# Graph-attention layer: setup pipelined by group of four row tiles, split-fp16 products for every column chunk, and the residual spread over DVE, ACT and Pool

A Trainium2 kernel in raw Bass, reviewed for correctness before it was run.

## The reference

~~~python
import numpy as np
import jax
import jax.numpy as jnp
def _softmax(x, axis=-1):
    return jax.nn.softmax(x, axis=axis)
def _gelu(x):
    return jax.nn.gelu(x, approximate=True)
def _silu(x):
    return jax.nn.silu(x)
def _sigmoid(x):
    return jax.nn.sigmoid(x)
def _layernorm(x, axis=-1, eps=1e-05):
    m = jnp.mean(x, axis=axis, keepdims=True)
    v = jnp.var(x, axis=axis, keepdims=True)
    return (x - m) / jnp.sqrt(v + eps)
def _scatter_add(tgt, idx, src, axis=0):
    return tgt.at[idx].add(src)
def _segment_sum(src, seg, n):
    return jax.ops.segment_sum(src, seg, n)
kernel_name = 'mk_adj_resnorm_d1_adj_r2_6e13eb'
def setup_inputs(seed: int=0):
    np.random.seed(seed)
    _w = jnp.asarray
    def _rec_inputs():
        import jax
        import jax.numpy as jnp
        _gk = jax.random.key(seed)
        x = -0.0002928 + 1 * jax.random.normal(jax.random.fold_in(_gk, 1), (4096, 256), jnp.float32)
        _a = jax.random.bernoulli(jax.random.fold_in(_gk, 2), 0.000976562, (4096, 4096))
        _a = jnp.logical_or(_a, jnp.swapaxes(_a, -1, -2))
        _a = jnp.logical_or(_a, jnp.eye(4096, dtype=bool))
        adj = _a.astype(jnp.int32)
        return (x, adj)
    x, adj = _rec_inputs()
    def _L0_gnn_setup():
        import jax, jax.numpy as jnp
        import numpy as np
        N = 4096
        IN_F = 256
        OUT_F = 256
        ALPHA = 0.2
        NEG_INF = -9000000000000000.0
        key = jax.random.key(seed)
        k1, k2, k3, k4, k5 = jax.random.split(key, 5)
        x = jax.random.normal(k1, (N, IN_F), dtype=jnp.float32)
        adj = jax.random.randint(k2, (N, N), 0, 2, dtype=jnp.int32)
        W = jax.random.normal(k3, (OUT_F, IN_F), dtype=jnp.float32) / np.sqrt(IN_F)
        a1 = jax.random.normal(k4, (OUT_F,), dtype=jnp.float32) / np.sqrt(2 * OUT_F)
        a2 = jax.random.normal(k5, (OUT_F,), dtype=jnp.float32) / np.sqrt(2 * OUT_F)
        return {'x': x, 'adj': adj, 'W': W, 'a1': a1, 'a2': a2}
    _L0_gnn_all = _L0_gnn_setup()
    _L0_gnn_in = {k: v for k, v in _L0_gnn_all.items() if k in ('W', 'a1', 'a2')}
    del _L0_gnn_all
    return {'x': x, 'adj': adj, 'L0_gnn_W': _L0_gnn_in['W'], 'L0_gnn_a1': _L0_gnn_in['a1'], 'L0_gnn_a2': _L0_gnn_in['a2']}
def reference(x, adj, L0_gnn_W, L0_gnn_a1, L0_gnn_a2):
    import jax
    import jax.numpy as jnp
    def _L0_gnn_ref(x, adj, W, a1, a2):
        import jax, jax.numpy as jnp
        import numpy as np
        N = 4096
        IN_F = 256
        OUT_F = 256
        ALPHA = 0.2
        NEG_INF = -9000000000000000.0
        h = x @ W.T
        src = h @ a1
        dst = h @ a2
        e = jax.nn.leaky_relu(src[:, None] + dst[None, :], negative_slope=ALPHA)
        e = jnp.where(adj == 0, jnp.float32(NEG_INF), e)
        attention = jax.nn.softmax(e, axis=1)
        h_prime = attention @ h
        return h_prime
    x = _layernorm(x + _L0_gnn_ref(x, adj, L0_gnn_W, L0_gnn_a1, L0_gnn_a2), axis=-1)
    return x
_drawn_inputs = setup_inputs
def setup_inputs(seed=0):
    import zlib
    import numpy as np
    out = dict(_drawn_inputs(seed))
    spreads = {}
    factors = {}
    for name, (base, spread) in spreads.items():
        noise = np.random.default_rng([zlib.crc32(name.encode()), seed]).standard_normal(out[name].shape)
        drawn = base * np.exp(spread * noise) if base else spread * noise
        out[name] = jnp.asarray(drawn.astype(out[name].dtype))
    for name, factor in factors.items():
        out[name] = (out[name] * factor).astype(out[name].dtype)
    return out
~~~

## The kernel before

This version passed the check below.

~~~python
import concourse.bass as bass
from concourse import mybir
from contextlib import ExitStack
fp32 = mybir.dt.float32
fp16 = mybir.dt.float16
bf16 = mybir.dt.bfloat16
i32 = mybir.dt.int32
ALU = mybir.AluOpType
ACT = mybir.ActivationFunctionType
AX = mybir.AxisListType
P = 128
ALPHA = 0.2
R = 4.0
BIG = 2.0 ** 62
SHIFT = 10.0
EPS = 1e-5
HTOP = 2.0 ** 14
BANK = 512
PERIOD = 6
def gat_layer(nc, x, adj, W, a1, a2, out):
    N, F = x.shape
    NT = N // P
    KB = F // P
    NH = 2
    HC = N // NH
    NC = 4
    CC = N // NC
    CB = CC // P
    RC = 3
    HG = CC // F
    NG = NT // HG
    NS = NC - 1
    LOOPS = (NT - 3) // PERIOD
    PEELED = range(LOOPS * PERIOD + 1, NT)
    adj_v = adj.rearrange("(t p) (h c) -> t p h c", p=P, h=NH)
    x_v = x.rearrange("(t p) f -> p t f", p=P)
    out_v = out.rearrange("(t p) f -> t p f", p=P)
    ctx = ExitStack()
    with ctx:
        def sb(name, shape, dt):
            return ctx.enter_context(nc.sbuf_tensor(name, shape, dt))
        def sem(name):
            return ctx.enter_context(nc.semaphore(name))
        x_sb = sb("x_sb", [P, NT, F], fp32)
        h_hi = sb("h_hi", [P, NT, F], fp16)
        h_lo = sb("h_lo", [P, NT, F], fp16)
        h_full = sb("h_full", [P, CB, F], fp32)
        d_row = sb("d_row", [P, N], fp32)
        s_col = sb("s_col", [P, NT], fp32)
        ident = sb("ident", [P, P], fp32)
        ones = sb("ones", [P, P], fp32)
        half = sb("half", [P, 1], fp32)
        w_sb = sb("w_sb", [P, KB, F], fp32)
        wT = sb("wT", [P, KB, F], fp32)
        a12 = sb("a12", [P, KB, 2], fp32)
        w12 = sb("w12", [P, KB, 2], fp32)
        d_col = sb("d_col", [P, NT], fp32)
        xT = sb("xT", [P, KB, N], fp32)
        mags = sb("mags", [P, NG + 1], fp32)
        mag2 = sb("mag2", [P, 2], fp32)
        top2 = sb("top2", [P, 2], fp32)
        bound = sb("bound", [P, 1], fp32)
        pow2 = sb("pow2", [P, 1], fp32)
        rpow2 = sb("rpow2", [P, 1], fp32)
        sigma = sb("sigma", [P, 1], fp32)
        adj_sb = sb("adj_sb", [P, 2 * NH, HC], i32)
        w = sb("w", [P, 2, N], fp32)
        half_ring = RC * CC // 2
        e_full = xT[:, 0, 0:CC]
        e_hi = xT[:, 0, CC:CC + half_ring].bitcast(fp16).rearrange("p (r c) -> p r c", r=RC)
        e_lo = xT[:, 1, 0:half_ring].bitcast(fp16).rearrange("p (r c) -> p r c", r=RC)
        wmax = sb("wmax", [P, 2, NH], fp32)
        negmax = sb("negmax", [P, 2], fp32)
        den = sb("den", [P, 3, NH], fp32)
        dsum = sb("dsum", [P, 2], fp32)
        rden = sb("rden", [P, 2], fp32)
        y = sb("y", [P, 2, F], fp32)
        stats = sb("stats", [P, 2, 6], fp32)
        mv = sb("mv", [P, 2, 2], fp32)
        veps = sb("veps", [P, 2], fp32)
        rstd = sb("rstd", [P, 2], fp32)
        o_sb = sb("o_sb", [P, 2, F], fp32)
        diag = w[:, 1, :].rearrange("p (t q) -> p t q", t=NT)
        tp = [ctx.enter_context(nc.psum_tensor(f"tp{r}", [P, CC], fp32)) for r in range(RC)]
        acc = [ctx.enter_context(nc.psum_tensor(f"acc{r}", [P, BANK], fp32)) for r in range(2)]
        w_in = sem("w_in")
        a_in = sem("a_in")
        x_in = [sem(f"x_in{g}") for g in range(NG)]
        consts = sem("consts")
        const_step = sem("const_step")
        wT_ready = sem("wT_ready")
        wT_copied = sem("wT_copied")
        w12_ready = sem("w12_ready")
        w12_copied = sem("w12_copied")
        xT_ready = sem("xT_ready")
        xT_even = sem("xT_even")
        xT_odd = sem("xT_odd")
        sd_ready = sem("sd_ready")
        sd_copied = sem("sd_copied")
        diag_done = sem("diag_done")
        drow_ready = sem("drow_ready")
        drow_copied = sem("drow_copied")
        mag_step = sem("mag_step")
        mag_ready = sem("mag_ready")
        top_ready = sem("top_ready")
        sigma_ready = sem("sigma_ready")
        h_ready = sem("h_ready")
        hhi_done = sem("hhi_done")
        hlo_done = sem("hlo_done")
        adj_in = [sem(f"adj_in{r}") for r in range(2 * NH)]
        u_done = sem("u_done")
        relu_done = sem("relu_done")
        v_done = sem("v_done")
        negmax_done = sem("negmax_done")
        exp_done = sem("exp_done")
        tp_done = sem("tp_done")
        hi_done = sem("hi_done")
        lo_done = sem("lo_done")
        prod_done = sem("prod_done")
        dve_step = sem("dve_step")
        y_done = sem("y_done")
        mv_done = sem("mv_done")
        veps_done = sem("veps_done")
        rstd_done = sem("rstd_done")
        norm_done = sem("norm_done")
        stored = [sem(f"stored{r}") for r in range(2)]
        block = ctx.enter_context(nc.Block())
        @block.sync
        def _(sp):
            sp.dma_start(w_sb[:], W.rearrange("(b p) k -> p b k", p=P)).then_inc(w_in, 16)
            with nc.allow_non_contiguous_dma(reason="2 x 256 numbers"):
                sp.dma_start(a12[:, :, 0], a1.rearrange("(b p) -> p b", p=P)).then_inc(a_in, 16)
                sp.dma_start(a12[:, :, 1], a2.rearrange("(b p) -> p b", p=P)).then_inc(a_in, 16)
            for g in range(NG):
                ts = slice(g * HG, (g + 1) * HG)
                sp.dma_start(x_sb[:, ts, :], x_v[:, ts, :]).then_inc(x_in[g], 16)
            def load(i, c, ring_used=True):
                for h in range(NH):
                    if ring_used:
                        sp.wait_ge(v_done, NH * PERIOD * i + NH * (c - 2) + h + 1)
                    r = NH * (c % 2) + h
                    sp.dma_start(adj_sb[:, r, :], adj_v[PERIOD * i + c, :, h, :]).then_inc(adj_in[r], 16)
            def store(i, c):
                sp.wait_ge(norm_done, PERIOD * i + c + 1)
                sp.dma_start(out_v[PERIOD * i + c, :, :], o_sb[:, c % 2, :]).then_inc(stored[c % 2], 16)
            load(0, 0, False)
            load(0, 1, False)
            load(0, 2)
            load(0, 3)
            with sp.Fori(0, LOOPS) as i:
                for c in range(1, PERIOD + 1):
                    load(i, c + 3)
                    store(i, c - 1)
            for t in PEELED:
                if t + 3 < NT:
                    load(0, t + 3)
                store(0, t - 1)
            store(0, NT - 1)
            for r in range(2):
                sp.wait_ge(stored[r], 16 * (NT // 2))
        @block.gpsimd
        def _(pool):
            nc.gpsimd.memset(ident[:], 0.0).then_inc(const_step, 1)
            pool.wait_ge(const_step, 1)
            nc.gpsimd.affine_select(out=ident[:], in_=ident[:], compare_op=ALU.not_equal, fill=1.0, base=0,
                                    pattern=[[-1, P]], channel_multiplier=1).then_inc(consts, 1)
            nc.gpsimd.memset(ones[:], 1.0).then_inc(consts, 1)
            nc.gpsimd.memset(half[:], -0.5).then_inc(consts, 1)
            pool.wait_ge(mag_ready, 1)
            nc.gpsimd.partition_all_reduce(top2[:], mag2[:], P, bass.bass_isa.ReduceOp.max).then_inc(top_ready, 1)
            def normalise(i, c, ring_used=True):
                r = c % 2
                pool.wait_ge(mv_done, PERIOD * i + c + 1)
                nc.gpsimd.nop(nofuse=True)
                nc.gpsimd.tensor_scalar(veps[:, r:r + 1], mv[:, r, 1:2], 1.0, EPS,
                                        ALU.mult, ALU.add).then_inc(veps_done, 1)
                pool.wait_ge(veps_done, PERIOD * i + c + 1)
                nc.gpsimd.tensor_tensor(rstd[:, r:r + 1], veps[:, r:r + 1], half[:],
                                        ALU.pow).then_inc(rstd_done, 1)
                pool.wait_ge(rstd_done, PERIOD * i + c + 1)
                if ring_used:
                    pool.wait_ge(stored[r], 16 * (PERIOD // 2) * i + 16 * (c // 2))
                nc.gpsimd.nop(nofuse=True)
                nc.gpsimd.tensor_scalar(o_sb[:, r, :], y[:, r, :], mv[:, r, 0:1], rstd[:, r:r + 1],
                                        ALU.subtract, ALU.mult).then_inc(norm_done, 1)
            for t in range(2):
                normalise(0, t, False)
            with pool.Fori(0, LOOPS) as i:
                for c in range(2, PERIOD + 2):
                    normalise(i, c)
            for t in range(LOOPS * PERIOD + 2, NT):
                normalise(0, t)
        @block.scalar
        def _(act):
            for g in range(1, NG, 2):
                act.wait_ge(xT_ready, g + 1)
                nc.scalar.copy(xT[:, :, g * HG * P:(g + 1) * HG * P],
                               tp[g % RC][:].rearrange("p (b n) -> p b n", b=KB)).then_inc(xT_odd, 1)
            for c in range(NC):
                act.wait_ge(drow_ready, c + 1)
                nc.scalar.activation(d_row[:, c * CC:(c + 1) * CC], tp[(NG + c) % RC][:], ACT.Copy,
                                     scale=(1 - ALPHA) / BIG).then_inc(drow_copied, 1)
            def relu(i, c, h, ring_used=True):
                if ring_used:
                    act.wait_ge(tp_done, NC * PERIOD * i + NC * (c - 2) + 2 * h + 2)
                    nc.scalar.nop(nofuse=True)
                nc.scalar.activation(w[:, c % 2, h * HC:(h + 1) * HC], d_row[:, h * HC:(h + 1) * HC], ACT.Relu,
                                     bias=s_col[:, bass.ds(PERIOD * i + c, 1)], scale=R).then_inc(relu_done, 1)
            def expo(i, c, h, ring_used=True):
                if h == 0:
                    act.wait_ge(negmax_done, PERIOD * i + c + 1)
                    if ring_used:
                        act.wait_ge(y_done, PERIOD * i + c - 2)
                v = w[:, c % 2, h * HC:(h + 1) * HC]
                nc.scalar.activation(v, v, ACT.Exp, bias=negmax[:, c % 2:c % 2 + 1], scale=BIG / R,
                                     accum_out=den[:, c % 3, h:h + 1]).then_inc(exp_done, 1)
            def high(i, c, k, ring_used=True):
                act.wait_ge(tp_done, NC * PERIOD * i + NC * c + k + 1)
                r = (NC * c + k) % RC
                if k == NC - 1:
                    if ring_used:
                        act.wait_ge(prod_done, NC * PERIOD * i + NC * c)
                    nc.scalar.copy(e_full, tp[r][:]).then_inc(hi_done, 1)
                else:
                    if ring_used:
                        act.wait_ge(prod_done, NC * PERIOD * i + NC * c + k - RC + 1)
                    nc.scalar.copy(e_hi[:, r, :], tp[r][:]).then_inc(hi_done, 1)
            act.wait_ge(drow_copied, NC)
            act.wait_ge(sd_copied, 2)
            relu(0, 0, 0, False)
            relu(0, 0, 1, False)
            relu(0, 1, 0, False)
            relu(0, 1, 1, False)
            act.wait_ge(sigma_ready, 1)
            for g in range(NG):
                act.wait_ge(h_ready, g + 1)
                nc.scalar.activation(h_hi[:, g * HG:(g + 1) * HG, :],
                                     tp[(NG + NC + g) % RC][:].rearrange("p (t f) -> p t f", t=HG),
                                     ACT.Copy, scale=sigma[:, 0:1]).then_inc(hhi_done, 1)
                if g == 2:
                    expo(0, 0, 0, False)
                if g == 4:
                    expo(0, 0, 1, False)
            def tile(i, c):
                t = c if type(i) is int else None
                high(i, c, 0, t != 0)
                if t is None or t + 2 < NT:
                    relu(i, c + 2, 0)
                high(i, c, 1, t != 0)
                if t is None or t + 1 < NT:
                    expo(i, c + 1, 0, t is None or t >= 2)
                high(i, c, 2, t != 0)
                if t is None or t + 1 < NT:
                    expo(i, c + 1, 1)
                high(i, c, 3, t != 0)
                if t is None or t + 2 < NT:
                    relu(i, c + 2, 1)
            tile(0, 0)
            tile(0, 1)
            for t in range(2, PERIOD + 1):
                tile(0, t)
            with act.Fori(1, LOOPS) as i:
                for c in range(1, PERIOD + 1):
                    tile(i, c)
            for t in PEELED:
                tile(0, t)
        @block.vector
        def _(dve):
            dve.wait_ge(wT_ready, 1)
            nc.vector.tensor_copy(wT[:], tp[0][:, 0:KB * F].rearrange("p (b f) -> p b f", b=KB)
                                  ).then_inc(wT_copied, 1)
            dve.wait_ge(w12_ready, 1)
            nc.vector.tensor_copy(w12[:], acc[0][:, 0:2 * KB].rearrange("p (b f) -> p b f", b=KB)
                                  ).then_inc(w12_copied, 1)
            for g in range(NG):
                dve.wait_ge(x_in[g], 16)
                nc.vector.tensor_reduce(mags[:, g:g + 1], x_sb[:, g * HG:(g + 1) * HG, :], AX.XY, ALU.max,
                                        apply_absolute_value=True).then_inc(mag_step, 1)
                if g % 2 == 0:
                    dve.wait_ge(xT_ready, g + 1)
                    nc.vector.tensor_copy(xT[:, :, g * HG * P:(g + 1) * HG * P],
                                          tp[g % RC][:].rearrange("p (b n) -> p b n", b=KB)
                                          ).then_inc(xT_even, 1)
            dve.wait_ge(sd_ready, 1)
            sd = acc[1][:, 0:2 * NT].rearrange("p (t k) -> p t k", k=2)
            nc.vector.tensor_copy(d_col[:], sd[:, :, 1]).then_inc(sd_copied, 1)
            nc.vector.tensor_scalar(s_col[:], sd[:, :, 0], R * (1 - ALPHA) / BIG, None, ALU.mult
                                    ).then_inc(sd_copied, 1)
            dve.wait_ge(sd_copied, 1)
            dve.wait_ge(consts, 3)
            nc.vector.tensor_tensor(diag, ident[:].unsqueeze(1).broadcast_to([P, NT, P]),
                                    d_col[:].unsqueeze(2).broadcast_to([P, NT, P]), ALU.mult
                                    ).then_inc(diag_done, 1)
            nc.vector.tensor_reduce(mag2[:, 1:2], w_sb[:], AX.XY, ALU.max,
                                    apply_absolute_value=True).then_inc(mag_step, 1)
            dve.wait_ge(mag_step, NG + 1)
            nc.vector.tensor_reduce(mag2[:, 0:1], mags[:, 0:NG], AX.X, ALU.max).then_inc(mag_ready, 1)
            dve.wait_ge(top_ready, 1)
            nc.vector.tensor_scalar(bound[:], top2[:, 0:1], top2[:, 1:2], float(F), ALU.mult, ALU.mult
                                    ).then_inc(mag_step, 1)
            dve.wait_ge(mag_step, NG + 2)
            nc.vector.tensor_scalar(rpow2[:], bound[:], 1e-30, None, ALU.max).then_inc(mag_step, 1)
            dve.wait_ge(mag_step, NG + 3)
            nc.vector.tensor_scalar(pow2[:].bitcast(i32), rpow2[:].bitcast(i32), 0x7F800000, None,
                                    ALU.bitwise_and).then_inc(mag_step, 1)
            dve.wait_ge(mag_step, NG + 4)
            nc.vector.reciprocal(rpow2[:], pow2[:]).then_inc(mag_step, 1)
            dve.wait_ge(mag_step, NG + 5)
            nc.vector.tensor_scalar(sigma[:], rpow2[:], HTOP, None, ALU.mult).then_inc(sigma_ready, 1)
            def edges(i, c, h):
                r = NH * (c % 2) + h
                dve.wait_ge(adj_in[r], 16 * (PERIOD // 2) * i + 16 * (c // 2 + 1))
                nc.vector.scalar_tensor_tensor(
                    out=adj_sb[:, r, :].bitcast(fp32), in0=adj_sb[:, r, :], scalar=0.0,
                    in1=d_row[:, h * HC:(h + 1) * HC], op0=ALU.is_equal, op1=ALU.subtract).then_inc(u_done, 1)
            def scores(i, c, h):
                r = NH * (c % 2) + h
                dve.wait_ge(u_done, NH * PERIOD * i + NH * c + h + 1)
                dve.wait_ge(relu_done, NH * PERIOD * i + NH * c + h + 1)
                if h:
                    dve.wait_ge(v_done, NH * PERIOD * i + NH * c + h)
                nc.vector.nop(nofuse=True)
                v = w[:, c % 2, h * HC:(h + 1) * HC]
                nc.vector.tensor_tensor_reduce(
                    out=v, in0=v, in1=adj_sb[:, r, :].bitcast(fp32), scale=1.0,
                    scalar=(wmax[:, c % 2, h - 1:h] if h else -3e38), op0=ALU.subtract, op1=ALU.max,
                    accum_out=wmax[:, c % 2, h:h + 1]).then_inc(v_done, 1)
            def row_max(i, c, ring_used=True):
                dve.wait_ge(v_done, NH * PERIOD * i + NH * (c + 1))
                if ring_used:
                    dve.wait_ge(exp_done, NH * PERIOD * i + NH * (c - 1))
                nc.vector.tensor_scalar(negmax[:, c % 2:c % 2 + 1], wmax[:, c % 2, NH - 1:NH], -BIG / R, SHIFT,
                                        ALU.mult, ALU.add).then_inc(negmax_done, 1)
            def low(i, c, k):
                dve.wait_ge(hi_done, NC * PERIOD * i + NC * c + k + 1)
                r = (NC * c + k) % RC
                nc.vector.tensor_tensor(e_lo[:, r, :], tp[r][:], e_hi[:, r, :], ALU.subtract
                                        ).then_inc(lo_done, 1)
            def residual(i, c, ring_used=True):
                r = c % 2
                step = 3 * PERIOD * i + 3 * c
                dve.wait_ge(prod_done, NC * PERIOD * i + NC * (c + 1))
                nc.vector.tensor_scalar(dsum[:, r:r + 1], den[:, c % 3, 0:1], den[:, c % 3, 1:2], sigma[:, 0:1],
                                        ALU.add, ALU.mult).then_inc(dve_step, 1)
                dve.wait_ge(dve_step, step + 1)
                nc.vector.reciprocal(rden[:, r:r + 1], dsum[:, r:r + 1]).then_inc(dve_step, 1)
                dve.wait_ge(dve_step, step + 2)
                if ring_used:
                    dve.wait_ge(norm_done, PERIOD * i + c - 1)
                nc.vector.scalar_tensor_tensor(
                    out=y[:, r, :], in0=acc[r][:, 0:F], scalar=rden[:, r:r + 1],
                    in1=x_sb[:, bass.ds(PERIOD * i + c, 1), :].rearrange("p t f -> p (t f)"),
                    op0=ALU.mult, op1=ALU.add).then_inc(y_done, 1)
                dve.wait_ge(y_done, PERIOD * i + c + 1)
                nc.vector.bn_stats(stats[:, r, :], y[:, r, :]).then_inc(dve_step, 1)
                dve.wait_ge(dve_step, step + 3)
                nc.vector.nop(nofuse=True)
                nc.vector.bn_aggr(mv[:, r, :], stats[:, r, :]).then_inc(mv_done, 1)
            dve.wait_ge(drow_copied, NC)
            edges(0, 0, 0)
            edges(0, 0, 1)
            scores(0, 0, 0)
            scores(0, 0, 1)
            row_max(0, 0, False)
            edges(0, 1, 0)
            scores(0, 1, 0)
            edges(0, 1, 1)
            for g in range(NG):
                dve.wait_ge(hhi_done, g + 1)
                hp = tp[(NG + NC + g) % RC][:].rearrange("p (t f) -> p t f", t=HG)
                if (g + 1) * HG > NS * CB:
                    b0 = g * HG - NS * CB
                    nc.vector.tensor_scalar(h_full[:, b0:b0 + HG, :], hp, sigma[:, 0:1], None, ALU.mult)
                nc.vector.scalar_tensor_tensor(
                    out=h_lo[:, g * HG:(g + 1) * HG, :], in0=hp, scalar=sigma[:, 0:1],
                    in1=h_hi[:, g * HG:(g + 1) * HG, :], op0=ALU.mult, op1=ALU.subtract).then_inc(hlo_done, 1)
            def tile(i, c):
                t = c if type(i) is int else None
                low(i, c, 0)
                if t is None or t + 1 < NT:
                    scores(i, c + 1, 1)
                    row_max(i, c + 1, t is None or t >= 1)
                low(i, c, 1)
                if t is None or t + 2 < NT:
                    edges(i, c + 2, 0)
                    scores(i, c + 2, 0)
                low(i, c, 2)
                if t != 0:
                    residual(i, c - 1, t is None or t >= 3)
                if t is None or t + 2 < NT:
                    edges(i, c + 2, 1)
            for t in range(PERIOD + 1):
                tile(0, t)
            with dve.Fori(1, LOOPS) as i:
                for c in range(1, PERIOD + 1):
                    tile(i, c)
            for t in PEELED:
                tile(0, t)
            residual(0, NT - 1)
        @block.tensor
        def _(pe):
            pe.wait_ge(consts, 3)
            pe.wait_ge(w_in, 16)
            pe.wait_ge(a_in, 32)
            for b in range(KB):
                for fb in range(KB):
                    last = nc.tensor.transpose(tp[0][:, b * F + fb * P:b * F + (fb + 1) * P],
                                               w_sb[:, fb, b * P:(b + 1) * P], ident[:])
            last.then_inc(wT_ready, 1)
            for b in range(KB):
                for fb in range(KB):
                    last = nc.tensor.matmul(acc[0][:, 2 * b:2 * b + 2], w_sb[:, fb, b * P:(b + 1) * P],
                                            a12[:, fb, :], start=(fb == 0), stop=(fb == KB - 1))
            last.then_inc(w12_ready, 1)
            pe.wait_ge(wT_copied, 1)
            for g in range(NG):
                pe.wait_ge(x_in[g], 16)
                if g >= RC:
                    before = g - RC
                    pe.wait_ge(xT_odd if before % 2 else xT_even, before // 2 + 1)
                for b in range(KB):
                    for u in range(HG):
                        last = nc.tensor.transpose(tp[g % RC][:, (b * HG + u) * P:(b * HG + u + 1) * P],
                                                   x_sb[:, g * HG + u, b * P:(b + 1) * P], ident[:])
                last.then_inc(xT_ready, 1)
            pe.wait_ge(w12_copied, 1)
            pe.wait_ge(xT_even, NG // 2)
            pe.wait_ge(xT_odd, NG // 2)
            for t in range(NT):
                for b in range(KB):
                    last = nc.tensor.matmul(acc[1][:, 2 * t:2 * t + 2], xT[:, b, t * P:(t + 1) * P],
                                            w12[:, b, :], start=(b == 0), stop=(b == KB - 1))
            last.then_inc(sd_ready, 1)
            pe.wait_ge(diag_done, 1)
            for c in range(NC):
                if c >= RC:
                    pe.wait_ge(drow_copied, c - RC + 1)
                for q in range(CC // BANK):
                    lo = c * CC + q * BANK
                    last = nc.tensor.matmul(tp[(NG + c) % RC][:, q * BANK:(q + 1) * BANK], ones[:],
                                            w[:, 1, lo:lo + BANK], start=True, stop=True)
                last.then_inc(drow_ready, 1)
            pe.wait_ge(drow_copied, NC)
            for g in range(NG):
                if g >= RC:
                    pe.wait_ge(hlo_done, g - RC + 1)
                for u in range(HG):
                    t = g * HG + u
                    for b in range(KB):
                        last = nc.tensor.matmul(tp[(NG + NC + g) % RC][:, u * F:(u + 1) * F],
                                                xT[:, b, t * P:(t + 1) * P], wT[:, b, :],
                                                start=(b == 0), stop=(b == KB - 1))
                last.then_inc(h_ready, 1)
            def flip(i, c, k, ring_used=True):
                if k % 2 == 0:
                    pe.wait_ge(exp_done, NH * PERIOD * i + NH * c + k // 2 + 1)
                if ring_used:
                    if (k - RC) % NC == NC - 1:
                        pe.wait_ge(hi_done, NC * PERIOD * i + NC * c + k - RC + 1)
                    else:
                        tiles, kk = (k - RC) // NC, (k - RC) % NC
                        pe.wait_ge(lo_done, NS * PERIOD * i + NS * (c + tiles) + kk + 1)
                r = (NC * c + k) % RC
                for b in range(CB):
                    j = k * CB + b
                    last = nc.tensor.transpose(tp[r][:, b * P:(b + 1) * P], w[:, c % 2, j * P:(j + 1) * P], ident[:])
                last.then_inc(tp_done, 1)
            def product(i, c, k, ring_used=True):
                r = (NC * c + k) % RC
                sums = acc[c % 2][:, 0:F]
                if k == 0 and ring_used:
                    pe.wait_ge(y_done, PERIOD * i + c - 1)
                if k < NS:
                    pe.wait_ge(lo_done, NS * PERIOD * i + NS * c + k + 1)
                    for b in range(CB):
                        j = k * CB + b
                        hi = e_hi[:, r, b * P:(b + 1) * P]
                        nc.tensor.matmul(sums, hi, h_hi[:, j, :], start=(j == 0), stop=False)
                        nc.tensor.matmul(sums, hi, h_lo[:, j, :], start=False, stop=False)
                        last = nc.tensor.matmul(sums, e_lo[:, r, b * P:(b + 1) * P], h_hi[:, j, :],
                                                start=False, stop=False)
                else:
                    pe.wait_ge(hi_done, NC * PERIOD * i + NC * c + k + 1)
                    for b in range(CB):
                        last = nc.tensor.matmul(sums, e_full[:, b * P:(b + 1) * P], h_full[:, b, :],
                                                start=False, stop=(b == CB - 1))
                last.then_inc(prod_done, 1)
            def tile(i, c):
                t = c if type(i) is int else None
                for k in range(NC):
                    if k + 2 < NC:
                        flip(i, c, k + 2, t != 0 or k + 2 >= RC)
                    elif t is None or t + 1 < NT:
                        flip(i, c + 1, k + 2 - NC)
                    product(i, c, k, t is None or t >= 2)
            pe.wait_ge(hlo_done, NG)
            flip(0, 0, 0, False)
            flip(0, 0, 1, False)
            for t in range(PERIOD + 1):
                tile(0, t)
            with pe.Fori(1, LOOPS) as i:
                for c in range(1, PERIOD + 1):
                    tile(i, c)
            for t in PEELED:
                tile(0, t)
_INS = ['x', 'adj', 'L0_gnn_W', 'L0_gnn_a1', 'L0_gnn_a2']
def kernel(**inputs):
    import numpy as _np
    import concourse.bacc as _bacc
    from concourse import mybir as _mybir
    from concourse.bass_utils import run_bass_kernel_spmd as _run
    nc = _bacc.Bacc("TRN2", target_bir_lowering=False, num_devices=1)
    arrays, args = {}, []
    for name in _INS:
        a = _np.ascontiguousarray(inputs[name])
        arrays[f"in_{name}_dram"] = a
        args.append(nc.dram_tensor(f"in_{name}_dram", a.shape, _mybir.dt.from_np(a.dtype), kind="ExternalInput").ap())
    shape = inputs['x'].shape
    out = nc.dram_tensor("out_0_dram", shape, _mybir.dt.float32, kind="ExternalOutput").ap()
    gat_layer(nc, *args, out)
    r = _run(nc, [arrays], core_ids=[0])
    return r.results[0]["out_0_dram"]
~~~

## The change

The setup now streams: transposes of x, the source/destination scores and the broadcast destination row advance group by group, using two `tp` buffers, the two banks of the third, and the two `acc` banks. The fourth column chunk of each tile drops its fp32 product and uses the same fp16 hi/lo split as the other three, which removes `h_full` and `e_full`. The residual is divided up: DVE inverts the row sum early, ACT scales the PSUM sum into `y`, Pool adds x, and DVE takes the moments two tiles later. The aim is to shorten the serial setup and take load off DVE and PE.

~~~diff
--- before.py
+++ after.py
@@ -28,9 +28,9 @@
     CB = CC // P
     RC = 3
     HG = CC // F
     NG = NT // HG
-    NS = NC - 1
+    GC = HG * P
     LOOPS = (NT - 3) // PERIOD
     PEELED = range(LOOPS * PERIOD + 1, NT)
     adj_v = adj.rearrange("(t p) (h c) -> t p h c", p=P, h=NH)
     x_v = x.rearrange("(t p) f -> p t f", p=P)
@@ -43,9 +43,8 @@
             return ctx.enter_context(nc.semaphore(name))
         x_sb = sb("x_sb", [P, NT, F], fp32)
         h_hi = sb("h_hi", [P, NT, F], fp16)
         h_lo = sb("h_lo", [P, NT, F], fp16)
-        h_full = sb("h_full", [P, CB, F], fp32)
         d_row = sb("d_row", [P, N], fp32)
         s_col = sb("s_col", [P, NT], fp32)
         ident = sb("ident", [P, P], fp32)
         ones = sb("ones", [P, P], fp32)
@@ -65,10 +64,9 @@
         sigma = sb("sigma", [P, 1], fp32)
         adj_sb = sb("adj_sb", [P, 2 * NH, HC], i32)
         w = sb("w", [P, 2, N], fp32)
         half_ring = RC * CC // 2
-        e_full = xT[:, 0, 0:CC]
-        e_hi = xT[:, 0, CC:CC + half_ring].bitcast(fp16).rearrange("p (r c) -> p r c", r=RC)
+        e_hi = xT[:, 0, 0:half_ring].bitcast(fp16).rearrange("p (r c) -> p r c", r=RC)
         e_lo = xT[:, 1, 0:half_ring].bitcast(fp16).rearrange("p (r c) -> p r c", r=RC)
         wmax = sb("wmax", [P, 2, NH], fp32)
         negmax = sb("negmax", [P, 2], fp32)
         den = sb("den", [P, 3, NH], fp32)
@@ -95,9 +93,10 @@
         xT_ready = sem("xT_ready")
         xT_even = sem("xT_even")
         xT_odd = sem("xT_odd")
         sd_ready = sem("sd_ready")
-        sd_copied = sem("sd_copied")
+        s_copied = sem("s_copied")
+        d_copied = sem("d_copied")
         diag_done = sem("diag_done")
         drow_ready = sem("drow_ready")
         drow_copied = sem("drow_copied")
         mag_step = sem("mag_step")
@@ -116,9 +115,12 @@
         tp_done = sem("tp_done")
         hi_done = sem("hi_done")
         lo_done = sem("lo_done")
         prod_done = sem("prod_done")
-        dve_step = sem("dve_step")
+        dsum_done = sem("dsum_done")
+        rden_done = sem("rden_done")
+        scaled_done = sem("scaled_done")
+        stats_done = sem("stats_done")
         y_done = sem("y_done")
         mv_done = sem("mv_done")
         veps_done = sem("veps_done")
         rstd_done = sem("rstd_done")
@@ -167,8 +169,15 @@
             nc.gpsimd.memset(ones[:], 1.0).then_inc(consts, 1)
             nc.gpsimd.memset(half[:], -0.5).then_inc(consts, 1)
             pool.wait_ge(mag_ready, 1)
             nc.gpsimd.partition_all_reduce(top2[:], mag2[:], P, bass.bass_isa.ReduceOp.max).then_inc(top_ready, 1)
+            def add_x(i, c):
+                r = c % 2
+                pool.wait_ge(scaled_done, PERIOD * i + c + 1)
+                nc.gpsimd.nop(nofuse=True)
+                nc.gpsimd.tensor_tensor(y[:, r, :], y[:, r, :],
+                                        x_sb[:, bass.ds(PERIOD * i + c, 1), :].rearrange("p t f -> p (t f)"),
+                                        ALU.add).then_inc(y_done, 1)
             def normalise(i, c, ring_used=True):
                 r = c % 2
                 pool.wait_ge(mv_done, PERIOD * i + c + 1)
                 nc.gpsimd.nop(nofuse=True)
@@ -183,24 +192,32 @@
                 nc.gpsimd.nop(nofuse=True)
                 nc.gpsimd.tensor_scalar(o_sb[:, r, :], y[:, r, :], mv[:, r, 0:1], rstd[:, r:r + 1],
                                         ALU.subtract, ALU.mult).then_inc(norm_done, 1)
             for t in range(2):
+                add_x(0, t)
                 normalise(0, t, False)
             with pool.Fori(0, LOOPS) as i:
                 for c in range(2, PERIOD + 2):
+                    add_x(i, c)
                     normalise(i, c)
             for t in range(LOOPS * PERIOD + 2, NT):
+                add_x(0, t)
                 normalise(0, t)
         @block.scalar
         def _(act):
-            for g in range(1, NG, 2):
-                act.wait_ge(xT_ready, g + 1)
-                nc.scalar.copy(xT[:, :, g * HG * P:(g + 1) * HG * P],
-                               tp[g % RC][:].rearrange("p (b n) -> p b n", b=KB)).then_inc(xT_odd, 1)
-            for c in range(NC):
-                act.wait_ge(drow_ready, c + 1)
-                nc.scalar.activation(d_row[:, c * CC:(c + 1) * CC], tp[(NG + c) % RC][:], ACT.Copy,
+            def d_group(g):
+                act.wait_ge(drow_ready, g + 1)
+                nc.scalar.activation(d_row[:, g * GC:(g + 1) * GC], acc[g % 2][:, 0:GC], ACT.Copy,
                                      scale=(1 - ALPHA) / BIG).then_inc(drow_copied, 1)
+            for g in range(NG):
+                if g % 2:
+                    act.wait_ge(xT_ready, g + 1)
+                    nc.scalar.copy(xT[:, :, g * GC:(g + 1) * GC],
+                                   tp[g % 2][:].rearrange("p (b n) -> p b n", b=KB)).then_inc(xT_odd, 1)
+                if g >= 2:
+                    d_group(g - 2)
+            d_group(NG - 2)
+            d_group(NG - 1)
             def relu(i, c, h, ring_used=True):
                 if ring_used:
                     act.wait_ge(tp_done, NC * PERIOD * i + NC * (c - 2) + 2 * h + 2)
                     nc.scalar.nop(nofuse=True)
@@ -209,34 +226,37 @@
             def expo(i, c, h, ring_used=True):
                 if h == 0:
                     act.wait_ge(negmax_done, PERIOD * i + c + 1)
                     if ring_used:
-                        act.wait_ge(y_done, PERIOD * i + c - 2)
+                        act.wait_ge(dsum_done, PERIOD * i + c - 2)
                 v = w[:, c % 2, h * HC:(h + 1) * HC]
                 nc.scalar.activation(v, v, ACT.Exp, bias=negmax[:, c % 2:c % 2 + 1], scale=BIG / R,
                                      accum_out=den[:, c % 3, h:h + 1]).then_inc(exp_done, 1)
             def high(i, c, k, ring_used=True):
                 act.wait_ge(tp_done, NC * PERIOD * i + NC * c + k + 1)
+                if ring_used:
+                    act.wait_ge(prod_done, NC * PERIOD * i + NC * c + k - RC + 1)
                 r = (NC * c + k) % RC
-                if k == NC - 1:
-                    if ring_used:
-                        act.wait_ge(prod_done, NC * PERIOD * i + NC * c)
-                    nc.scalar.copy(e_full, tp[r][:]).then_inc(hi_done, 1)
-                else:
-                    if ring_used:
-                        act.wait_ge(prod_done, NC * PERIOD * i + NC * c + k - RC + 1)
-                    nc.scalar.copy(e_hi[:, r, :], tp[r][:]).then_inc(hi_done, 1)
-            act.wait_ge(drow_copied, NC)
-            act.wait_ge(sd_copied, 2)
+                nc.scalar.copy(e_hi[:, r, :], tp[r][:]).then_inc(hi_done, 1)
+            def scaled(i, c, ring_used=True):
+                r = c % 2
+                act.wait_ge(prod_done, NC * PERIOD * i + NC * (c + 1))
+                act.wait_ge(rden_done, PERIOD * i + c + 1)
+                if ring_used:
+                    act.wait_ge(norm_done, PERIOD * i + c - 1)
+                nc.scalar.activation(y[:, r, :], acc[r][:, 0:F], ACT.Copy, scale=rden[:, r:r + 1]
+                                     ).then_inc(scaled_done, 1)
+            act.wait_ge(drow_copied, NG)
+            act.wait_ge(s_copied, NG)
             relu(0, 0, 0, False)
             relu(0, 0, 1, False)
             relu(0, 1, 0, False)
             relu(0, 1, 1, False)
             act.wait_ge(sigma_ready, 1)
             for g in range(NG):
                 act.wait_ge(h_ready, g + 1)
                 nc.scalar.activation(h_hi[:, g * HG:(g + 1) * HG, :],
-                                     tp[(NG + NC + g) % RC][:].rearrange("p (t f) -> p t f", t=HG),
+                                     tp[g % RC][:].rearrange("p (t f) -> p t f", t=HG),
                                      ACT.Copy, scale=sigma[:, 0:1]).then_inc(hhi_done, 1)
                 if g == 2:
                     expo(0, 0, 0, False)
                 if g == 4:
@@ -248,14 +268,18 @@
                     relu(i, c + 2, 0)
                 high(i, c, 1, t != 0)
                 if t is None or t + 1 < NT:
                     expo(i, c + 1, 0, t is None or t >= 2)
+                if t != 0:
+                    scaled(i, c - 1, t is None or t >= 3)
                 high(i, c, 2, t != 0)
                 if t is None or t + 1 < NT:
                     expo(i, c + 1, 1)
-                high(i, c, 3, t != 0)
+                high(i, c, 3)
                 if t is None or t + 2 < NT:
                     relu(i, c + 2, 1)
+                if t == NT - 1:
+                    scaled(i, c)
             tile(0, 0)
             tile(0, 1)
             for t in range(2, PERIOD + 1):
                 tile(0, t)
@@ -271,27 +295,33 @@
                                   ).then_inc(wT_copied, 1)
             dve.wait_ge(w12_ready, 1)
             nc.vector.tensor_copy(w12[:], acc[0][:, 0:2 * KB].rearrange("p (b f) -> p b f", b=KB)
                                   ).then_inc(w12_copied, 1)
-            for g in range(NG):
+            def sd_group(g):
+                ts = slice(g * HG, (g + 1) * HG)
+                dve.wait_ge(sd_ready, g + 1)
+                sd = tp[RC - 1][:, BANK * (g % 2):BANK * (g % 2) + 2 * HG].rearrange("p (t k) -> p t k", k=2)
+                nc.vector.tensor_copy(d_col[:, ts], sd[:, :, 1]).then_inc(d_copied, 1)
+                nc.vector.tensor_scalar(s_col[:, ts], sd[:, :, 0], R * (1 - ALPHA) / BIG, None, ALU.mult
+                                        ).then_inc(s_copied, 1)
+                dve.wait_ge(d_copied, g + 1)
+                if g == 0:
+                    dve.wait_ge(consts, 3)
+                nc.vector.tensor_tensor(diag[:, ts, :], ident[:].unsqueeze(1).broadcast_to([P, HG, P]),
+                                        d_col[:, ts].unsqueeze(2).broadcast_to([P, HG, P]), ALU.mult
+                                        ).then_inc(diag_done, 1)
+            for g in range(NG):
+                if g % 2 == 0:
+                    dve.wait_ge(xT_ready, g + 1)
+                    nc.vector.tensor_copy(xT[:, :, g * GC:(g + 1) * GC],
+                                          tp[g % 2][:].rearrange("p (b n) -> p b n", b=KB)
+                                          ).then_inc(xT_even, 1)
                 dve.wait_ge(x_in[g], 16)
                 nc.vector.tensor_reduce(mags[:, g:g + 1], x_sb[:, g * HG:(g + 1) * HG, :], AX.XY, ALU.max,
                                         apply_absolute_value=True).then_inc(mag_step, 1)
-                if g % 2 == 0:
-                    dve.wait_ge(xT_ready, g + 1)
-                    nc.vector.tensor_copy(xT[:, :, g * HG * P:(g + 1) * HG * P],
-                                          tp[g % RC][:].rearrange("p (b n) -> p b n", b=KB)
-                                          ).then_inc(xT_even, 1)
-            dve.wait_ge(sd_ready, 1)
-            sd = acc[1][:, 0:2 * NT].rearrange("p (t k) -> p t k", k=2)
-            nc.vector.tensor_copy(d_col[:], sd[:, :, 1]).then_inc(sd_copied, 1)
-            nc.vector.tensor_scalar(s_col[:], sd[:, :, 0], R * (1 - ALPHA) / BIG, None, ALU.mult
-                                    ).then_inc(sd_copied, 1)
-            dve.wait_ge(sd_copied, 1)
-            dve.wait_ge(consts, 3)
-            nc.vector.tensor_tensor(diag, ident[:].unsqueeze(1).broadcast_to([P, NT, P]),
-                                    d_col[:].unsqueeze(2).broadcast_to([P, NT, P]), ALU.mult
-                                    ).then_inc(diag_done, 1)
+                if g >= 1:
+                    sd_group(g - 1)
+            sd_group(NG - 1)
             nc.vector.tensor_reduce(mag2[:, 1:2], w_sb[:], AX.XY, ALU.max,
                                     apply_absolute_value=True).then_inc(mag_step, 1)
             dve.wait_ge(mag_step, NG + 1)
             nc.vector.tensor_reduce(mag2[:, 0:1], mags[:, 0:NG], AX.X, ALU.max).then_inc(mag_ready, 1)
@@ -335,29 +365,25 @@
                 dve.wait_ge(hi_done, NC * PERIOD * i + NC * c + k + 1)
                 r = (NC * c + k) % RC
                 nc.vector.tensor_tensor(e_lo[:, r, :], tp[r][:], e_hi[:, r, :], ALU.subtract
                                         ).then_inc(lo_done, 1)
-            def residual(i, c, ring_used=True):
+            def inv_sum(i, c, ring_used=True):
                 r = c % 2
-                step = 3 * PERIOD * i + 3 * c
-                dve.wait_ge(prod_done, NC * PERIOD * i + NC * (c + 1))
+                dve.wait_ge(exp_done, NH * PERIOD * i + NH * (c + 1))
+                if ring_used:
+                    dve.wait_ge(scaled_done, PERIOD * i + c - 1)
                 nc.vector.tensor_scalar(dsum[:, r:r + 1], den[:, c % 3, 0:1], den[:, c % 3, 1:2], sigma[:, 0:1],
-                                        ALU.add, ALU.mult).then_inc(dve_step, 1)
-                dve.wait_ge(dve_step, step + 1)
-                nc.vector.reciprocal(rden[:, r:r + 1], dsum[:, r:r + 1]).then_inc(dve_step, 1)
-                dve.wait_ge(dve_step, step + 2)
-                if ring_used:
-                    dve.wait_ge(norm_done, PERIOD * i + c - 1)
-                nc.vector.scalar_tensor_tensor(
-                    out=y[:, r, :], in0=acc[r][:, 0:F], scalar=rden[:, r:r + 1],
-                    in1=x_sb[:, bass.ds(PERIOD * i + c, 1), :].rearrange("p t f -> p (t f)"),
-                    op0=ALU.mult, op1=ALU.add).then_inc(y_done, 1)
+                                        ALU.add, ALU.mult).then_inc(dsum_done, 1)
+                dve.wait_ge(dsum_done, PERIOD * i + c + 1)
+                nc.vector.reciprocal(rden[:, r:r + 1], dsum[:, r:r + 1]).then_inc(rden_done, 1)
+            def moments(i, c):
+                r = c % 2
                 dve.wait_ge(y_done, PERIOD * i + c + 1)
-                nc.vector.bn_stats(stats[:, r, :], y[:, r, :]).then_inc(dve_step, 1)
-                dve.wait_ge(dve_step, step + 3)
+                nc.vector.bn_stats(stats[:, r, :], y[:, r, :]).then_inc(stats_done, 1)
+                dve.wait_ge(stats_done, PERIOD * i + c + 1)
                 nc.vector.nop(nofuse=True)
                 nc.vector.bn_aggr(mv[:, r, :], stats[:, r, :]).then_inc(mv_done, 1)
-            dve.wait_ge(drow_copied, NC)
+            dve.wait_ge(drow_copied, NG)
             edges(0, 0, 0)
             edges(0, 0, 1)
             scores(0, 0, 0)
             scores(0, 0, 1)
@@ -366,38 +392,38 @@
             scores(0, 1, 0)
             edges(0, 1, 1)
             for g in range(NG):
                 dve.wait_ge(hhi_done, g + 1)
-                hp = tp[(NG + NC + g) % RC][:].rearrange("p (t f) -> p t f", t=HG)
-                if (g + 1) * HG > NS * CB:
-                    b0 = g * HG - NS * CB
-                    nc.vector.tensor_scalar(h_full[:, b0:b0 + HG, :], hp, sigma[:, 0:1], None, ALU.mult)
+                hp = tp[g % RC][:].rearrange("p (t f) -> p t f", t=HG)
                 nc.vector.scalar_tensor_tensor(
                     out=h_lo[:, g * HG:(g + 1) * HG, :], in0=hp, scalar=sigma[:, 0:1],
                     in1=h_hi[:, g * HG:(g + 1) * HG, :], op0=ALU.mult, op1=ALU.subtract).then_inc(hlo_done, 1)
             def tile(i, c):
                 t = c if type(i) is int else None
                 low(i, c, 0)
+                inv_sum(i, c, t is None or t >= 2)
                 if t is None or t + 1 < NT:
                     scores(i, c + 1, 1)
                     row_max(i, c + 1, t is None or t >= 1)
                 low(i, c, 1)
                 if t is None or t + 2 < NT:
                     edges(i, c + 2, 0)
                     scores(i, c + 2, 0)
                 low(i, c, 2)
-                if t != 0:
-                    residual(i, c - 1, t is None or t >= 3)
                 if t is None or t + 2 < NT:
                     edges(i, c + 2, 1)
+                low(i, c, 3)
+                if t is None or t >= 2:
+                    moments(i, c - 2)
             for t in range(PERIOD + 1):
                 tile(0, t)
             with dve.Fori(1, LOOPS) as i:
                 for c in range(1, PERIOD + 1):
                     tile(i, c)
             for t in PEELED:
                 tile(0, t)
-            residual(0, NT - 1)
+            moments(0, NT - 2)
+            moments(0, NT - 1)
         @block.tensor
         def _(pe):
             pe.wait_ge(consts, 3)
             pe.wait_ge(w_in, 16)
@@ -412,55 +438,66 @@
                     last = nc.tensor.matmul(acc[0][:, 2 * b:2 * b + 2], w_sb[:, fb, b * P:(b + 1) * P],
                                             a12[:, fb, :], start=(fb == 0), stop=(fb == KB - 1))
             last.then_inc(w12_ready, 1)
             pe.wait_ge(wT_copied, 1)
-            for g in range(NG):
+            def x_group(g):
                 pe.wait_ge(x_in[g], 16)
-                if g >= RC:
-                    before = g - RC
-                    pe.wait_ge(xT_odd if before % 2 else xT_even, before // 2 + 1)
+                if g >= 2:
+                    pe.wait_ge(xT_odd if g % 2 else xT_even, g // 2)
                 for b in range(KB):
                     for u in range(HG):
-                        last = nc.tensor.transpose(tp[g % RC][:, (b * HG + u) * P:(b * HG + u + 1) * P],
+                        last = nc.tensor.transpose(tp[g % 2][:, (b * HG + u) * P:(b * HG + u + 1) * P],
                                                    x_sb[:, g * HG + u, b * P:(b + 1) * P], ident[:])
                 last.then_inc(xT_ready, 1)
-            pe.wait_ge(w12_copied, 1)
-            pe.wait_ge(xT_even, NG // 2)
-            pe.wait_ge(xT_odd, NG // 2)
-            for t in range(NT):
-                for b in range(KB):
-                    last = nc.tensor.matmul(acc[1][:, 2 * t:2 * t + 2], xT[:, b, t * P:(t + 1) * P],
-                                            w12[:, b, :], start=(b == 0), stop=(b == KB - 1))
-            last.then_inc(sd_ready, 1)
-            pe.wait_ge(diag_done, 1)
-            for c in range(NC):
-                if c >= RC:
-                    pe.wait_ge(drow_copied, c - RC + 1)
-                for q in range(CC // BANK):
-                    lo = c * CC + q * BANK
-                    last = nc.tensor.matmul(tp[(NG + c) % RC][:, q * BANK:(q + 1) * BANK], ones[:],
-                                            w[:, 1, lo:lo + BANK], start=True, stop=True)
-                last.then_inc(drow_ready, 1)
-            pe.wait_ge(drow_copied, NC)
-            for g in range(NG):
+            def sd_group(g):
+                pe.wait_ge(xT_odd if g % 2 else xT_even, g // 2 + 1)
+                if g >= 2:
+                    pe.wait_ge(s_copied, g - 1)
+                for u in range(HG):
+                    t = g * HG + u
+                    for b in range(KB):
+                        last = nc.tensor.matmul(tp[RC - 1][:, BANK * (g % 2) + 2 * u:BANK * (g % 2) + 2 * u + 2],
+                                                xT[:, b, t * P:(t + 1) * P], w12[:, b, :],
+                                                start=(b == 0), stop=(b == KB - 1))
+                last.then_inc(sd_ready, 1)
+            def d_group(g):
+                pe.wait_ge(diag_done, g + 1)
+                if g >= 2:
+                    pe.wait_ge(drow_copied, g - 1)
+                nc.tensor.matmul(acc[g % 2][:, 0:GC], ones[:], w[:, 1, g * GC:(g + 1) * GC],
+                                 start=True, stop=True).then_inc(drow_ready, 1)
+            def h_group(g):
+                if g == 0:
+                    pe.wait_ge(xT_even, NG // 2)
+                    pe.wait_ge(xT_odd, NG // 2)
+                if g == RC - 1:
+                    pe.wait_ge(s_copied, NG)
                 if g >= RC:
                     pe.wait_ge(hlo_done, g - RC + 1)
                 for u in range(HG):
                     t = g * HG + u
                     for b in range(KB):
-                        last = nc.tensor.matmul(tp[(NG + NC + g) % RC][:, u * F:(u + 1) * F],
+                        last = nc.tensor.matmul(tp[g % RC][:, u * F:(u + 1) * F],
                                                 xT[:, b, t * P:(t + 1) * P], wT[:, b, :],
                                                 start=(b == 0), stop=(b == KB - 1))
                 last.then_inc(h_ready, 1)
+            pe.wait_ge(w12_copied, 1)
+            for g in range(NG):
+                x_group(g)
+                if g >= 1:
+                    sd_group(g - 1)
+                if g >= 2:
+                    d_group(g - 2)
+            sd_group(NG - 1)
+            d_group(NG - 2)
+            d_group(NG - 1)
+            for g in range(NG):
+                h_group(g)
             def flip(i, c, k, ring_used=True):
                 if k % 2 == 0:
                     pe.wait_ge(exp_done, NH * PERIOD * i + NH * c + k // 2 + 1)
                 if ring_used:
-                    if (k - RC) % NC == NC - 1:
-                        pe.wait_ge(hi_done, NC * PERIOD * i + NC * c + k - RC + 1)
-                    else:
-                        tiles, kk = (k - RC) // NC, (k - RC) % NC
-                        pe.wait_ge(lo_done, NS * PERIOD * i + NS * (c + tiles) + kk + 1)
+                    pe.wait_ge(lo_done, NC * PERIOD * i + NC * c + k - RC + 1)
                 r = (NC * c + k) % RC
                 for b in range(CB):
                     j = k * CB + b
                     last = nc.tensor.transpose(tp[r][:, b * P:(b + 1) * P], w[:, c % 2, j * P:(j + 1) * P], ident[:])
@@ -468,23 +505,17 @@
             def product(i, c, k, ring_used=True):
                 r = (NC * c + k) % RC
                 sums = acc[c % 2][:, 0:F]
                 if k == 0 and ring_used:
-                    pe.wait_ge(y_done, PERIOD * i + c - 1)
-                if k < NS:
-                    pe.wait_ge(lo_done, NS * PERIOD * i + NS * c + k + 1)
-                    for b in range(CB):
-                        j = k * CB + b
-                        hi = e_hi[:, r, b * P:(b + 1) * P]
-                        nc.tensor.matmul(sums, hi, h_hi[:, j, :], start=(j == 0), stop=False)
-                        nc.tensor.matmul(sums, hi, h_lo[:, j, :], start=False, stop=False)
-                        last = nc.tensor.matmul(sums, e_lo[:, r, b * P:(b + 1) * P], h_hi[:, j, :],
-                                                start=False, stop=False)
-                else:
-                    pe.wait_ge(hi_done, NC * PERIOD * i + NC * c + k + 1)
-                    for b in range(CB):
-                        last = nc.tensor.matmul(sums, e_full[:, b * P:(b + 1) * P], h_full[:, b, :],
-                                                start=False, stop=(b == CB - 1))
+                    pe.wait_ge(scaled_done, PERIOD * i + c - 1)
+                pe.wait_ge(lo_done, NC * PERIOD * i + NC * c + k + 1)
+                for b in range(CB):
+                    j = k * CB + b
+                    hi = e_hi[:, r, b * P:(b + 1) * P]
+                    nc.tensor.matmul(sums, hi, h_hi[:, j, :], start=(j == 0), stop=False)
+                    nc.tensor.matmul(sums, hi, h_lo[:, j, :], start=False, stop=False)
+                    last = nc.tensor.matmul(sums, e_lo[:, r, b * P:(b + 1) * P], h_hi[:, j, :],
+                                            start=False, stop=(j == NT - 1))
                 last.then_inc(prod_done, 1)
             def tile(i, c):
                 t = c if type(i) is int else None
                 for k in range(NC):
~~~

## The check

The check is the build for the chip, then a run in the instruction-level simulator with its race detector on. The run must end, and the outputs must be finite and agree with the reference within bounds. The ways it can end:

A. it passes
B. a data race: two accesses to the same memory (SBUF, PSUM or DRAM) that nothing orders, a PSUM bank conflict among them
C. a semaphore race: a wait that different increments can meet, or an increment or clear that is not ordered with a wait and can change what the wait sees
D. deadlock or hang: instructions wait on each other for ever, whether the build finds the cycle, the simulator stops, or the run times out
E. NaN or inf turns up in an output or on the way
F. wrong values: finite, but they differ from the reference by more than the check allows
G. a read of memory that was never written or still holds another tile's data, or an access out of bounds
H. the build refuses the kernel: no space, an operand or instruction that the hardware rules do not allow, or a check of the builder such as low-precision accumulation
I. the chip stops the program with an error

## The review, before the run

Constants: NT=32, NG=8, HG=4, GC=512, NC=4, RC=3, LOOPS=4. In the Fori loops tiles are 6i+c, and 24i, 6i and 12i keep every mod-3 and mod-2 ring index fixed.

**Setup PSUM.**
- `tp[g % 2]`: group g waits `xT_odd if g % 2 else xT_even, g // 2`. For g=2 that is one even copy, for g=3 one odd copy. Safe.
- `tp[2]`: even and odd groups sit in separate banks. PE waits `s_copied, g - 1`, so group g-2 is out. The `d_col` copy precedes the `s_col` op on DVE, so in-order completion covers it. The old code relied on the same for `h_full`.
- `acc[g % 2]`: `drow_copied, g - 1` frees group g-2, and `w12_copied` is waited before group 0.
- PE no longer waits for all of `drow_copied`. The first product follows `hlo_done, NG`; that chain passes through `hhi_done`, which ACT reaches only after its last d_group.
- `h_group`: `tp[0]` and `tp[1]` are freed by the xT waits, `tp[2]` by `s_copied, NG`, later slots by `hlo_done`.

**Setup progress.** PE runs x0, x1, sd0, x2, sd1, d0, x3, and so on. DVE reaches sd_group(g-1) after copying an even group. ACT reaches d_group(g-2) after copying an odd one. Each wait names an earlier item. All three engines finish 8 groups.

**Diagonal.** It lives in `w[:, 1, :]`. ACT overwrites it in relu(0,1) only after eight `drow_ready`, so PE has finished reading.

**Chunk ring, n=4t+k.**
- flip waits `lo_done` ≥ n-2, freeing chunk n-3 from both readers, since low follows high.
- high waits `prod_done` ≥ n-2, freeing `e_hi`. low inherits that through `hi_done` for `e_lo`.
- high(0,3) now waits `prod_done` ≥ 1, which product(0,0) supplies before it is needed.
- `e_hi` and `e_lo` overlay xT only after `tp_done`, behind all h matmuls.

**Residual rings.**
- `den`, three deep: exp(T) waits `dsum_done` ≥ T-2, so tile T-3 has been read.
- `rden`: inv_sum(T) waits `scaled_done` ≥ T-1. The same wait covers `dsum`, because scaled(T-2) followed its reciprocal.
- `acc`: product(T,0) waits `scaled_done` ≥ T-1.
- `y`: scaled(T) waits `norm_done` ≥ T-1, which follows add, moments and normalise of T-2. `mv` and `stats` inherit it through `y_done`.
- Pool reads `x_sb` without waiting on `x_in`. The chain PE `x_in`, `prod_done`, `scaled_done` orders it.
- moments runs for T=0..29 in tiles 2..31, then 30 and 31. scaled runs for T=0..30, then 31 under `t == NT - 1`. Each new per-tile semaphore ends at 32.

**Main-loop deadlock.** This place deserves the least trust: moments moved to the end of DVE tile T+2, while SP still issues `load(i, c + 3)` and `store(i, c - 1)` in one queue.
- load(t+2) follows store(t-3), which needs moments(t-3) at the end of DVE tile t-1. The first use is edges(t+2,0) in DVE tile t. That is tight and slower, but acyclic.
- ACT in tile t waits in scaled(t-1) for normalise(t-3), hence for DVE tile t-1. Its last low needs high(t-1,3), already issued.
- `rden_done` ≥ t comes from DVE tile t-1, and product(t-1,3) needs only low(t-1,3).
- At the tail, scaled(31) needs normalise(29), whose moments run at the end of DVE tile 31. No cycle.

**Build and shapes.** SBUF shrinks by 8 KiB, and PSUM stays at eight banks. `NS`, `h_full`, `dve_step` and `sd_copied` have no users left. ACT Copy with a pointer scale was already used for `h_hi`. The register-indexed operand on Pool is new there, though DVE already used the same slice; its maximum index is 25.

**Numerics.** Chunk 3 takes the same split that already passed on chunks 0 to 2. exp peaks near e^10 = 22026, inside fp16. `stop=(j == NT - 1)` and `start=(j == 0)` match the 32 blocks. The trainium skill's PSUM page says start clears the whole bank's written bits; groups sharing a bank run one after another, so no partial sum is lost.

Chances: A 88%, B 4%, C 1%, D 3%, E 0.5%, F 1%, G 0.5%, H 2%, I 0%.
Forecast: A.

## The result

The version passed the check.

## An earlier try

An earlier version of this change deadlocked:

~~~text
DeadlockException: Deadlock detected!
simulate(): machine quiescent with 47 timeline(s) still parked — deadlock:
  core 0 I-1336: parked on SemWait { wait: SyncWait { sync_type: semaphore, id: 142, ant_name: Some("hi_done"), wait_mode: sem_ge_imm, wait_value: Some(7), wait_reg: None }, receive_overhead_ns: 7 }
  core 0 I-1338: parked on DeviceAcquire { device: Engine { engine: DVE, component: WAIT_STAGE }, role: OTHER, parts: DeviceParts { mask: 65535, mode: 0 } }
  core 0 I-1340: parked on DeviceAcquire { device: Engine { engine: DVE, component: WAIT_STAGE }, role: OTHER, parts: DeviceParts { mask: 65535, mode: 0 } }
  core 0 I-1342: parked on DeviceAcquire { device: Engine { engine: DVE, component: WAIT_STAGE }, role: OTHER, parts: DeviceParts { mask: 65535, mode: 0 } }
  core 0 I-1344: parked on DeviceAcquire { device: Engine { engine: DVE, component: WAIT_STAGE }, role: OTHER, parts: DeviceParts { mask: 65535, mode: 0 } }
  core 0 I-1346: parked on DeviceAcquire { device: Engine { engine: DVE, component: WAIT_STAGE }, role: OTHER, parts: DeviceParts { mask: 65535, mode: 0 } }
[cut]
~~~

From that version to this one:

~~~diff
--- before.py
+++ after.py
@@ -400,6 +400,7 @@
             def tile(i, c):
                 t = c if type(i) is int else None
                 low(i, c, 0)
+                inv_sum(i, c, t is None or t >= 2)
                 if t is None or t + 1 < NT:
                     scores(i, c + 1, 1)
                     row_max(i, c + 1, t is None or t >= 1)
@@ -408,8 +409,6 @@
                     edges(i, c + 2, 0)
                     scores(i, c + 2, 0)
                 low(i, c, 2)
-                if t != 0:
-                    inv_sum(i, c - 1, t is None or t >= 3)
                 if t is None or t + 2 < NT:
                     edges(i, c + 2, 1)
                 low(i, c, 3)
@@ -422,7 +421,6 @@
                     tile(i, c)
             for t in PEELED:
                 tile(0, t)
-            inv_sum(0, NT - 1)
             moments(0, NT - 2)
             moments(0, NT - 1)
         @block.tensor
~~~

## Why

**The place that decided it: `inv_sum` against `scaled`.** In the earlier try, DVE tile t ran `low(i, c, 2)` and then `inv_sum(i, c - 1, t is None or t >= 3)`. ACT tile t runs `scaled(i, c - 1, t is None or t >= 3)` and then `high(i, c, 2, t != 0)`.

`scaled(t-1)` waits on `act.wait_ge(rden_done, PERIOD * i + c + 1)`, which `inv_sum(t-1)` posts. So `high(t,2)` stood behind `scaled(t-1)` on ACT, and `inv_sum(t-1)` stood behind `low(t,2)` on DVE. `low(t,2)` waited for `high(t,2)`, and `scaled(t-1)` waited for `inv_sum(t-1)`: a cycle.

The tool text fits. It shows a wait for `hi_done` to reach 7. Only `low` waits on `hi_done`, with value NC\*c + k + 1 before the Fori, so 7 = 4·1 + 2 + 1 is tile 1, k = 2. Tile 1 is also the first with `t != 0`, so the first to call `scaled` and that `inv_sum`.

The passing version runs `inv_sum(t)` right after `low(t,0)` in the same tile. Of DVE's work, `scaled(t-1)` on ACT then needs nothing later than tile t-1. `inv_sum(t)` itself waits for `exp_done` ≥ 2(t+1), issued on ACT in tile t-1 or in setup, and for `scaled_done` ≥ t-1, from ACT tile t-1. Both precede `high(t,0)`, which DVE has already consumed through `low(t,0)`. The edge that closed the cycle is gone.

**Late moments and the store queue.** `moments(t-2)` sits at the end of DVE tile t. `scaled(t-1)` waits for normalise(t-3), hence for `moments(t-3)` in DVE tile t-1. On SP, load(t+2) comes after store(t-3), which has the same requirement; DVE first uses that load in tile t. Each wait points back one tile. Moving `moments` a whole tile later would make `scaled(t-1)` wait on the end of DVE tile t, whose `low(t,2)` needs `high(t,2)` behind `scaled(t-1)`: the same kind of cycle (not run).

**The chunk ring, now uniform.** With chunk number n = 4t + k, `flip` waits `lo_done` ≥ n-2, which frees the PSUM slot. `high` waits `prod_done` ≥ n-2, which frees `e_hi`. The call became `high(i, c, 3)`, without `t != 0`. Chunk 3 of tile 0 reuses ring slot 0, so `high(0,3)` must follow `product(0,0)`. The explicit wait states this, although PE also issues `flip(0,3)` after `product(0,0)` and `high(0,3)` waits for that flip's `tp_done`.

**The setup.** x groups alternate `tp[0]` and `tp[1]` under `pe.wait_ge(xT_odd if g % 2 else xT_even, g // 2)`. Score groups alternate the two banks of `tp[2]` under `pe.wait_ge(s_copied, g - 1)`. Broadcast groups alternate `acc` under `pe.wait_ge(drow_copied, g - 1)`. Asking for one count less of `drow_copied` would, at an odd g, let PE write an `acc` bank that ACT still reads (not run). The other two waits are also backed by earlier waits in PE's order: the xT wait in `sd_group(g-2)`, and the `diag_done` wait in `d_group(g-2)`, whose DVE instruction follows the `s_col` one.

**Residual buffers.** `scaled(T)` waits `norm_done` ≥ T-1, so `y` of T-2 has been added to, measured and normalised. `product(T,0)` waits `scaled_done` ≥ T-1 before it restarts the same `acc` bank. `expo(T)` waits `dsum_done` ≥ T-2, so the three-deep `den` slot of T-3 has been read.

**Numbers.** The fourth chunk takes the split the other three already used. `start=(j == 0)` and `stop=(j == NT - 1)` span all 32 blocks.

**Not settled.** The pass does not show the numerical margin, which edges the race detector relied on, or whether the version is faster. The deadlock listing is cut, so the ACT half of the cycle comes from code order and not from printed lines. The placement of `inv_sum` is the only difference shown between the two versions, though, and one version deadlocked while the other passed.

## On a chip

By the PSUM page of the Trainium skill, two engines in the same bank and quadrant at once raise a collision error and spoil data, so the shared `tp` and `acc` banks depend on their semaphores holding under real timing; no run on a chip is shown. Nothing shown measures the accuracy of Pool's `ALU.pow` on hardware, or the time Pool's two-input `add_x` costs beside DVE.

## The review in hindsight

The forecast was right. The deciding step is the line "`rden_done` ≥ t comes from DVE tile t-1, and product(t-1,3) needs only low(t-1,3)." It places the producer of `rden` one tile before the ACT wait. The earlier try differed in exactly that: its `inv_sum(t-1)` stood in DVE tile t behind `low(t,2)`, and it deadlocked.

One real weakness is the weighting. The review named the late `moments` and the SP queue as the place of least trust and, in the deadlock part, gave `rden_done` a single clause. It did not list what `inv_sum(t)` itself waits for on ACT, namely `exp_done` and `scaled_done`, when judging deadlock; it cited that `scaled_done` wait for buffer reuse alone. Both turn out to come from ACT tile t-1 or earlier, so the conclusion stands, but that half of the cycle check was missing.

The setup remark "Each wait names an earlier item" was backed by an ordered list for PE alone, with one sentence each for DVE and ACT. "Tight and slower" about the loads had no timing behind it.

## What to carry to other kernels

When a step is split across in-order engines, write each engine's calls for one tile in code order and check every new wait against what its producer must pass first. A value consumed in the middle of one engine's tile must not be produced behind an item that needs what that engine runs after the consuming wait: here `inv_sum(t-1)` after `low(t,2)` deadlocked and after `low(t-1,0)` passed. Turn the wait value in a deadlock report into tile and chunk with the wait's own formula; it names one stuck wait from which to trace the cycle.
